# A change to a kernel

A Trainium2 kernel in raw Bass. Each change is traced through the code before it is run; then its result is given, and at the end why.

## The inputs

From the reference program:

~~~python
kernel_name = 'mk_xattn_ffn_d1_seqx_r4_f7578e'
_drawn_inputs = setup_inputs
def setup_inputs(seed: int=0):
    np.random.seed(seed)
    _w = jnp.asarray
    def _rec_inputs():
        import jax
        import jax.numpy as jnp
        _rk = jax.random.key(seed)
        x = 7.22e-05 + 1 * jax.random.normal(jax.random.fold_in(_rk, 1), (4, 512, 512), jnp.float32)
        _lenS = 512 - jax.random.randint(jax.random.fold_in(_rk, 7), (4,), 0, max(1, 512 // 4) + 1, jnp.int32)
        _lenS2 = 512 - jax.random.randint(jax.random.fold_in(_rk, 8), (4,), 0, max(1, 512 // 4) + 1, jnp.int32)
        _ctx_2048P = jax.random.normal(jax.random.fold_in(_rk, 11), (4, 16, 512), jnp.float32)
        _ctx_2048c = jax.random.dirichlet(jax.random.fold_in(_rk, 511), 0.3 * jnp.ones((16,), jnp.float32), (4, 512))
        _ctx_2048t = jnp.einsum('bsk,bkd->bsd', _ctx_2048c, _ctx_2048P)
        _ctx_2048t = _ctx_2048t * jax.lax.rsqrt(jnp.mean(jnp.square(_ctx_2048t)) + 1e-12) * 0.953939
        ctx_2048 = 4.13588e-05 + 0.999923 * (_ctx_2048t + 0.3 * jax.random.normal(jax.random.fold_in(_rk, 611), (4, 512, 512), jnp.float32))
        return (x, ctx_2048)
    x, ctx_2048 = _rec_inputs()
    def _L0_xattn_setup():
        import jax, jax.numpy as jnp
        import numpy as np
        N_HEAD = 8
        ALPHA = 5.0
        EPS = 1e-12
        def _l2norm(x, axis):
            n = jnp.sqrt(jnp.sum(x * x, axis=axis, keepdims=True))
            return x / jnp.maximum(n, EPS)
        key = jax.random.key(seed)
        kq, kk, kv = jax.random.split(key, 3)
        B, D, T = (4, 256, 512)
        q = jax.random.normal(kq, (B, D, T), dtype=jnp.float32)
        k = jax.random.normal(kk, (B, D, T), dtype=jnp.float32)
        v = jax.random.normal(kv, (B, D, T), dtype=jnp.float32)
        return {'q': q, 'k': k, 'v': v}
    _L0_xattn_all = _L0_xattn_setup()
    _L0_xattn_in = {k: v for k, v in _L0_xattn_all.items() if k in ()}
    del _L0_xattn_all
    def _L0_ffn_setup():
        import jax, jax.numpy as jnp
        import numpy as np
        B, T, D, E, H = (4, 512, 512, 4, 2048)
        TOPK = 2
        CAPACITY_FACTOR = 1
        key = jax.random.key(seed)
        k0, k1, k2, k3 = jax.random.split(key, 4)
        x = jax.random.normal(k0, (B, T, D), dtype=jnp.float32)
        Wg = jax.random.normal(k1, (D, E), dtype=jnp.float32) * 0.02
        bg = jnp.zeros((E,), dtype=jnp.float32)
        W1 = jax.random.normal(k2, (E, D, H), dtype=jnp.float32) * (1.0 / np.sqrt(D))
        W2 = jax.random.normal(k3, (E, H, D), dtype=jnp.float32) * (1.0 / np.sqrt(H))
        return {'x': x, 'Wg': Wg, 'bg': bg, 'W1': W1, 'W2': W2}
    _L0_ffn_all = _L0_ffn_setup()
    _L0_ffn_in = {k: v for k, v in _L0_ffn_all.items() if k in ('Wg', 'bg', 'W1', 'W2')}
    del _L0_ffn_all
    return {'x': x, 'ctx_2048': ctx_2048, 'L0_ffn_Wg': _L0_ffn_in['Wg'], 'L0_ffn_bg': _L0_ffn_in['bg'], 'L0_ffn_W1': _L0_ffn_in['W1'], 'L0_ffn_W2': _L0_ffn_in['W2']}
def setup_inputs(seed=0):
    import zlib
    import numpy as np
    out = dict(_drawn_inputs(seed))
    spreads = {'L0_ffn_bg': (0.0, 0.1)}
    factors = {}
    for name, (base, spread) in spreads.items():
        noise = np.random.default_rng([zlib.crc32(name.encode()), seed]).standard_normal(out[name].shape)
        drawn = base * np.exp(spread * noise) if base else spread * noise
        out[name] = jnp.asarray(drawn.astype(out[name].dtype))
    for name, factor in factors.items():
        out[name] = (out[name] * factor).astype(out[name].dtype)
    return out
~~~

## The kernel

This version passes the check below. Parts that the changes do not touch are left out, as marked.

~~~python
from contextlib import ExitStack
import concourse.bass as bass
from concourse import mybir
F32 = mybir.dt.float32
F32R = mybir.dt.float32r
BF16 = mybir.dt.bfloat16
I32 = mybir.dt.int32
U32 = mybir.dt.uint32
ALU = mybir.AluOpType
ACT = mybir.ActivationFunctionType
AX_X = mybir.AxisListType.X
P = 128
B, S, D = 4, 512, 512
HEADS = 8
DH = S // HEADS
ALPHA = 5.0
NORM_EPS2 = 1e-24
LN_EPS = 1e-5
N_TOK = B * S
UNITS = N_TOK // P
TT = D // P
E, H = 4, 2048
CAP = N_TOK // E
ST = CAP // P
KD = D // P
MT = H // P
CHUNK_M = 2
CHUNKS = MT // CHUNK_M
RAW_BUFS, SPLIT_BUFS = 2, 4
AHEAD = 2
XT_AT = 8
CW = CHUNK_M * P
HALF = KD * CW
KEY_LO, KEY_RANGE, WAYS, ROUNDS = -32.0, 64.0, 32, 6
KEY_CLAMP = 16.64
KEY_OUT = -128.0
NO_SLOT = 4096.0
SIGNS = N_TOK // 2
QUARTERS = 4
PAY = 3
NO_TOKEN = 2.0 * N_TOK
EARLY = UNITS - 2
NARROW = 64
REP = NARROW // 2
C_IDENT, C_BEFORE, C_ONES, C_BLOCK, C_IOTA = (P * n for n in range(5))
C_KVEC = 5 * P
C_PICK = C_KVEC + 1
C_TOK = C_PICK + E
C_TIE = C_TOK + UNITS
C_OFFD = C_TIE + E * E
C_RESET = C_OFFD + E * E
C_ALL = C_RESET + E * 2 * UNITS
def constants():
# ... lines 54 to 58 left out
    c[:, C_ONES:C_ONES + P] = 1
    c[:, C_BLOCK:C_BLOCK + P] = p[:, None] // WAYS == p[None, :] // WAYS
    c[:, C_IOTA:C_IOTA + P] = p[None, :]
    c[:, C_KVEC] = p % WAYS + 1
    c[:, C_PICK:C_PICK + E] = p[:, None] == WAYS * np.arange(E)[None, :]
    c[:, C_TOK:C_TOK + UNITS] = p[:, None] + P * np.arange(UNITS)[None, :] - NO_TOKEN
    i, j = np.divmod(np.arange(E * E), E)
# ... lines 66 to 69 left out
def xattn_moe_kernel(nc, x, ctx_in, Wg, bg, W1, W2, consts, out):
# ... lines 71 to 73 left out
    x2n_dram = nc.dram_tensor("x2n_dram", (N_TOK, D), F32, kind="Internal").ap()
    with ExitStack() as stack:
        def sem(name):
            return stack.enter_context(nc.semaphore(name))
        def keep(name, shape, dt=F32):
            return stack.enter_context(nc.sbuf_tensor(name, shape, dt))
        cst = keep("cst", [P, C_ALL])
        wg = keep("wg", [P, KD, NARROW])
        wg_e = keep("wg_e", [P, KD, E])
# ... lines 83 to 94 left out
        key = keep("key", [P, UNITS, E])
        key_b = keep("key_b", [P, UNITS, E])
        other = keep("other", [P, UNITS, E])
        clamped = keep("clamped", [P, UNITS, E])
        key_w = keep("key_w", [P, UNITS, E, WAYS])
        thr = keep("thr", [P, 1])
        low = keep("low", [P, 1])
        count = keep("count", [P, 1])
        enough = keep("enough", [P, 1], BF16)
        junk = keep("junk", [P, N_TOK - SIGNS], BF16)
        junk_a = keep("junk_a", [P, SIGNS], BF16)
        excess = keep("excess", [P, 1])
        twice = keep("twice", [P, 1])
        twice0 = keep("twice0", [P, 1])
        n_next = keep("n_next", [P, 1])
        low_new = keep("low_new", [P, 1])
        high = keep("high", [P, 1])
        lowpick = keep("lowpick", [P, 2, E])
        t_low = keep("t_low", [P, E])
        t_high = keep("t_high", [P, E])
        mask = keep("mask", [P, E, 2, UNITS], BF16)
        before_b = keep("before_b", [P, P], BF16)
        ones_b = keep("ones_b", [P, P], BF16)
        block_b = keep("block_b", [P, P], BF16)
        thr_base = keep("thr_base", [P, 1])
        count0 = keep("count0", [P, 1])
        p_hi = keep("p_hi", [P, UNITS, E], F32R)
        p_lo = keep("p_lo", [P, UNITS, E], F32R)
# ... lines 123 to 132 left out
        prob_all = keep("prob_all", [P, E, ST])
        credit = keep("credit", [P, 1])
        ident = cst[:, C_IDENT:C_IDENT + P]
        with ExitStack() as phase:
            def att(name, shape, dt=F32):
                return phase.enter_context(nc.sbuf_tensor(name, shape, dt))
# ... lines 139 to 170 left out
        with ExitStack() as phase:
            def ffn(name, shape, dt=F32):
                return phase.enter_context(nc.sbuf_tensor(name, shape, dt))
# ... lines 174 to 181 left out
        four = stack.enter_context(nc.psum_tensor("four", [P, 4, 512], F32))
        two = [stack.enter_context(nc.psum_tensor(f"two{n}", [P, 512], F32)) for n in range(2)]
        bank_t = stack.enter_context(nc.psum_tensor("bank_t", [P, 512], F32))
        bank_m = stack.enter_context(nc.psum_tensor("bank_m", [P, 512], F32))
# ... lines 186 to 242 left out
        step = sem("step")
# ... lines 244 to 247 left out
        thr_done = sem("thr_done")
        signs_done = sem("signs_done")
        enough_done = sem("enough_done")
        n_ready = sem("n_ready")
# ... lines 252 to 257 left out
        found_ready = sem("found_ready")
        idx_done = sem("idx_done")
        prob_done = sem("prob_done")
# ... lines 261 to 273 left out
        y_done = sem("y_done")
        scattered = sem("scattered")
        block = stack.enter_context(nc.Block())
        def number(u):
            return 2 * u[0] + u[1]
        def after(u):
            return (u[0], 1) if u[1] == 0 else (u[0] + 1, 0)
        def before(u):
            return (u[0], 0) if u[1] == 1 else (u[0] - 1, 1)
        def run_units(engine, unit):
            last = UNITS // 2 - 1
            unit((0, 0), 0, 3)
            unit((0, 1), 1, 3)
            unit((1, 0), 2, 3)
            with engine.Fori(1, last - 1) as h:
                unit((h, 1), 3, 3)
                unit((h + 1, 0), 3, 3)
            unit((last - 1, 1), 3, 2)
            unit((last, 0), 3, 1)
            unit((last, 1), 3, 0)
        def run_experts(engine, expert):
            with engine.Fori(0, E - 1) as e:
                expert(e, False)
            expert(E - 1, True)
        def raw_halves(n):
            return (raw[n][:, 0:HALF].rearrange("p (k c) -> p k c", k=KD),
                    raw[n][:, HALF:2 * HALF].rearrange("p (m d) -> p m d", m=CHUNK_M))
        @block.sync
        def _(sp):
            def load_x(u):
                n = number(u)
                sp.dma_start(x_all[:, bass.ds(n, 1), :],
                             x_rows[bass.ds(n * P, P), :].rearrange("p (a d) -> p a d", a=1)
                             ).then_inc(x_in[u[1]], 16)
            def load_c(u):
                sp.dma_start(c_sb[u[1]][:, :], c_rows[bass.ds(number(u) * P, P), :]).then_inc(c_in[u[1]], 16)
            def load_chunk(e, c):
                n = c % RAW_BUFS
                up, down = raw_halves(n)
                sp.dma_start(up, W1[bass.ds(e, 1), :, c * CW:(c + 1) * CW]
                             .rearrange("a (k p) c -> p (a k) c", p=P)).then_inc(raw_in[n], 16)
                sp.dma_start(down, W2[bass.ds(e, 1), c * CW:(c + 1) * CW, :]
                             .rearrange("a (m p) d -> p (a m) d", p=P)).then_inc(raw_in[n], 16)
            load_x((0, 0))
            load_c((0, 0))
            sp.dma_start(ident, consts[:, C_IDENT:C_IDENT + P]).then_inc(ident_in, 16)
            sp.dma_start(cst[:, C_BEFORE:], consts[:, C_BEFORE:]).then_inc(cst_in, 16)
            sp.dma_start(wg_e[:, :, :], Wg.rearrange("(k p) e -> p k e", p=P)).then_inc(wg_in, 16)
            load_x((0, 1))
            load_c((0, 1))
            sp.dma_start(bgb[:, :], bg.rearrange("(a e) -> a e", a=1).broadcast_to([P, E])).then_inc(bg_in, 16)
            def store_unit(u):
                n = number(u)
                sp.wait_ge(x2_done, n + 1)
                sp.dma_start(out_rows[bass.ds(n * P, P), :].rearrange("p (a d) -> p a d", a=1),
                             x_all[:, bass.ds(n, 1), :]).then_inc(x2_stored, 16)
                sp.wait_ge(x2n_done, n + 1)
                sp.dma_start(x2n_dram[bass.ds(n * P, P), :], x2n[u[1]][:, :]).then_inc(x2n_stored[u[1]], 16)
            def load_next(u):
                n = number(u)
                sp.wait_ge(xn_done, n - 1)
                load_x(u)
                sp.wait_ge(k_split, n - 1)
                sp.wait_ge(v_ready, n - 1)
                load_c(u)
# ... lines 339 to 353 left out
            def expert(e, last):
                for c in range(CHUNKS):
                    k = c + RAW_BUFS
                    if last and k >= CHUNKS:
                        break
                    sp.wait_ge(wlo_done, e * CHUNKS + c + 1)
                    load_chunk(e if k < CHUNKS else e + 1, k % CHUNKS)
# ... lines 361 to 366 left out
        def _(pool):
            def inv_sqrt(dst, src, n):
                return nc.gpsimd.tensor_tensor(dst, src, power[:, 0:n], ALU.pow)
# ... lines 370 to 373 left out
            def prepare(u):
                pool.wait_ge(var_done, number(u) + 1)
                inv_sqrt(rstd[:, :], var_e[:, :], 1).then_inc(rstd_done, 1)
            def query_norms(u):
                pool.wait_ge(ssq_floor, number(u) + 1)
                inv_sqrt(rnorm[u[1]][:, 1, :, :].rearrange("p t h -> p (t h)"), ss_max[:, 8:16], 8
                         ).then_inc(rq_done, 1)
            def key_norms(u):
                pool.wait_ge(ssk_floor, number(u) + 1)
                inv_sqrt(rnorm[u[1]][:, 0, :, :].rearrange("p t h -> p (t h)"), ss_max[:, 0:8], 8
                         ).then_inc(rk_done, 1)
            def key_remainders(u, prepared):
# ... lines 386 to 391 left out
                for h in range(2):
# ... lines 393 to 395 left out
                    nc.gpsimd.tensor_tensor(k_hl[h][u[1]][DH * (1 - h):DH * (2 - h), :], c_sb[u[1]][ch, :],
                                                   k_hl[h][u[1]][ch, :].bitcast(F32), ALU.subtract
                                                   ).then_inc(k_split if h else k_half, 1)
                pool.wait_ge(k_split, n + 1)
            def finish(u):
                n = number(u)
                pool.wait_ge(var2_done, n + 1)
                inv_sqrt(rstd2[:, :], var2_e[:, :], 1).then_inc(rstd2_done, 1)
# ... lines 404 to 410 left out
            def unit(u, behind, ahead):
                if ahead:
                    key_remainders(after(u), ahead > 1)
                    if behind:
                        pool.wait_ge(exp_done, TT * number(u))
                    key_norms(after(u))
                if behind:
                    finish(before(u))
                if ahead > 1:
                    query_norms(after(after(u)))
                if ahead > 2:
                    prepare(after(after(after(u))))
            run_units(pool, unit)
            def first_low(c):
                pool.wait_ge(whi_done, c + 1)
                nc.gpsimd.tensor_tensor(w_lo[c][:, :], raw[c][:, :], w_hi[c][:, :].bitcast(F32), ALU.subtract
                                        ).then_inc(wlo_done, 1)
# ... lines 428 to 437 left out
            def gather_x(e):
                pool.wait_ge(idx_done, e + 1)
                for t in range(ST):
                    nc.gpsimd.indirect_dma_start(
                        x_got[:, t, :], None, x2n_dram,
                        bass.IndirectOffsetOnAxis(idx_all[:, e, t:t + 1], 0),
                        bounds_check=N_TOK - 1, oob_is_err=False).then_inc(x_gathered[t], 16)
            gather_x(0)
            for e in range(E):
# ... lines 447 to 451 left out
                for t in range(ST):
                    nc.gpsimd.indirect_dma_start(
                        o_got[:, t, :], None, out_rows,
                        bass.IndirectOffsetOnAxis(idx_all[:, e, t:t + 1], 0),
                        bounds_check=N_TOK - 1, oob_is_err=False).then_inc(o_gathered, 16)
                for t in range(ST):
                    pool.wait_ge(y_done, ST * (e + 1) + t + 1)
                    nc.gpsimd.indirect_dma_start(
                        out_rows, bass.IndirectOffsetOnAxis(idx_all[:, e, t:t + 1], 0), o_got[:, t, :], None,
                        bounds_check=N_TOK - 1, oob_is_err=False).then_inc(scattered, 16)
        @block.scalar
        def _(act):
            def square_queries(u, reused):
                n = number(u)
                act.wait_ge(xt_done, n + 1)
                if reused:
                    act.wait_ge(ssq_done, n)
                nc.scalar.activation(x_sq[:, :], bank_m[:, :], ACT.Square).then_inc(xsq_done, 1)
            def take_v(u, behind):
                n = number(u)
                act.wait_ge(v_ready, n + 1)
                if behind > 1:
                    act.wait_ge(pv_done, TT * (n - 1))
                nc.scalar.activation(v_t[u[1]][:, :, 0:4:3, :],
                                     bank_t[:, :].rearrange("p (t h d) -> p t h d", t=TT, h=2),
                                     ACT.Copy).then_inc(v_taken, 1)
                if behind:
                    act.wait_ge(ssk_done, n)
                nc.scalar.activation(c_sq[:, :], bank_t[:, :], ACT.Square).then_inc(csq_done, 1)
            def round_keys(u, reused):
                n = number(u)
                act.wait_ge(c_in[u[1]], 16 * (u[0] + 1))
                if reused:
                    act.wait_ge(scores_ready, TT * (n - 1))
                for h in range(2):
                    ch = slice(DH * h, DH * (h + 1))
                    last = nc.scalar.activation(k_hl[h][u[1]][ch, :], c_sb[u[1]][ch, :], ACT.Copy)
                last.then_inc(khi_done, 1)
            def repeat_queries(u):
                act.wait_ge(q_done, number(u) + 1)
                for h in range(2):
                    last = nc.scalar.activation(q_hh[h][u[1]][DH * (1 - h):DH * (2 - h), :],
                                                q_f[DH * h:DH * (h + 1), :], ACT.Copy)
                last.then_inc(q_twice, 1)
            def exponentials(u, t, reused):
                g = TT * number(u) + t
                act.wait_ge(scores_ready, g + 1)
                if reused:
                    act.wait_ge(pv_done, g - 1)
                for h in range(2):
                    last = nc.scalar.activation(prob[h][t % 2][:, :], s_ps[:, 2 * (t % 2) + h, :], ACT.Exp,
                                                scale=rnorm[u[1]][:, 0, t, h:h + 1])
                last.then_inc(exp_done, 1)
            def take_o(u, reused):
                n = number(u)
                act.wait_ge(pv_done, TT * (n + 1))
                if reused:
                    act.wait_ge(on_done, n)
                nc.scalar.activation(p_sum[0:DH, :], o_ps[0][DH:P, :], ACT.Copy)
                nc.scalar.activation(o_sb[0:DH, :], o_ps[0][0:DH, :], ACT.Copy).then_inc(o_taken[0], 1)
                nc.scalar.activation(p_sum[DH:P, :], o_ps[1][0:DH, :], ACT.Copy).then_inc(sum_taken, 1)
                nc.scalar.activation(o_sb[DH:P, :], o_ps[1][DH:P, :], ACT.Copy).then_inc(o_taken[1], 1)
            def take_x2t(u):
                act.wait_ge(x2t_ready, number(u) + 1)
                nc.scalar.activation(x2n_t[:, :, :], bank_t[:, :].rearrange("p (k t) -> p k t", k=KD),
                                     ACT.Copy).then_inc(x2t_taken, 1)
# ... lines 518 to 545 left out
            def split_hi(e, c):
                act.wait_ge(raw_in[c % RAW_BUFS], 32 * ((CHUNKS // RAW_BUFS) * e + c // RAW_BUFS + 1))
                nc.scalar.activation(w_hi[c % SPLIT_BUFS][:, :], raw[c % RAW_BUFS][:, :], ACT.Copy
                                     ).then_inc(whi_done, 1)
            for c in range(AHEAD):
                split_hi(0, c)
            def count_signs(r):
                act.wait_ge(thr_done, r + 1)
                nc.scalar.activation(junk_a[:, :], four_flat[:, 0:SIGNS], ACT.Sign, scale=-1.0, bias=thr[:, 0:1],
                                     accum_out=excess[:, :]).then_inc(signs_done, 1)
            act.wait_ge(key_t, 1)
            count_signs(0)
# ... lines 558 to 567 left out
            def expert(e, last):
                for m in range(MT):
                    n = MT * e + m
                    act.wait_ge(z_ready, n + 1)
                    nc.scalar.activation(h_f[m % 2][:, :], z_ps[m % 2][:, :], ACT.Gelu)
                    nc.scalar.activation(h_hi[m % 2][:, :], z_ps[m % 2][:, :], ACT.Gelu).then_inc(gelu_done, 1)
                    if m % CHUNK_M == 0:
                        c = m // CHUNK_M + AHEAD
                        if c < CHUNKS:
                            split_hi(e, c)
                        elif not last:
                            split_hi(e + 1, c - CHUNKS)
            run_experts(act, expert)
        @block.vector
        def _(dve):
            def statistics(u):
                n = number(u)
                dve.wait_ge(x_in[u[1]], 16 * (u[0] + 1))
                nc.vector.bn_stats(stats[:, :], x_all[:, bass.ds(n, 1), :].rearrange("p a d -> p (a d)")
                                   ).then_inc(bn_done, 1)
                dve.wait_ge(bn_done, n + 1)
                nc.vector.memset(pad[:, :], 0.0)
                nc.vector.bn_aggr(mv[:, :], stats[:, :]).then_inc(mv_done, 1)
                dve.wait_ge(mv_done, n + 1)
                nc.vector.tensor_scalar(var_e[:, :], mv[:, 1:2], LN_EPS, None, ALU.add).then_inc(var_done, 1)
            def normalize(u):
                n = number(u)
                dve.wait_ge(rstd_done, n + 1)
                nc.vector.tensor_scalar(x_norm[:, :], x_all[:, bass.ds(n, 1), :].rearrange("p a d -> p (a d)"),
                                        mv[:, 0:1], rstd[:, 0:1], ALU.subtract, ALU.mult).then_inc(xn_done, 1)
            def sum_query_squares(u):
                n = number(u)
                dve.wait_ge(xsq_done, n + 1)
                nc.vector.tensor_reduce(ss[:, 8:16], x_sq[:, :].rearrange("p (g d) -> p g d", d=DH), AX_X,
                                        ALU.add).then_inc(ssq_done, 1)
                dve.wait_ge(ssq_done, n + 1)
                nc.vector.tensor_scalar(ss_max[:, 8:16], ss[:, 8:16], NORM_EPS2, None, ALU.max
                                        ).then_inc(ssq_floor, 1)
            def sum_key_squares(u):
                n = number(u)
                dve.wait_ge(csq_done, n + 1)
                nc.vector.tensor_reduce(ss[:, 0:8], c_sq[:, :].rearrange("p (g d) -> p g d", d=DH), AX_X,
                                        ALU.add).then_inc(ssk_done, 1)
                dve.wait_ge(ssk_done, n + 1)
                nc.vector.tensor_scalar(ss_max[:, 0:8], ss[:, 0:8], NORM_EPS2, None, ALU.max
                                        ).then_inc(ssk_floor, 1)
            def take_logits(u):
                n = number(u)
                dve.wait_ge(logit_ready, n + 1)
                nc.vector.tensor_tensor(logits[:, bass.ds(n, 1), :].rearrange("p a e -> p (a e)"),
                                        bank_t[:, 0:E], bgb[:, :], ALU.add).then_inc(logit_done, 1)
# ... lines 619 to 638 left out
            def widen_queries(u):
                dve.wait_ge(rq_done, number(u) + 1)
                nc.vector.tensor_copy(wide_q[:, :, :, :], rnorm[u[1]][:, 1, :, :].unsqueeze(3)
                                      .broadcast_to([P, TT, 2, DH])).then_inc(wq_done, 1)
            def invert_sums(u):
                n = number(u)
                dve.wait_ge(sum_taken, n + 1)
                nc.vector.reciprocal(p_inv[:, :], p_sum[:, :]).then_inc(inv_done, 1)
            def residual(u):
# ... lines 648 to 650 left out
                dve.wait_ge(inv_done, n + 1)
                nc.vector.tensor_tensor(o_norm[:, :], o_sb[:, :], p_inv[:, :], ALU.mult).then_inc(on_done, 1)
                dve.wait_ge(on_done, n + 1)
                nc.vector.tensor_tensor(xu, xu, o_norm[:, :], ALU.add).then_inc(x2_done, 1)
# ... lines 655 to 662 left out
            def normalize_x2(u, reused):
                n = number(u)
                xu = x_all[:, bass.ds(n, 1), :].rearrange("p a d -> p (a d)")
                dve.wait_ge(rstd2_done, n + 1)
                if reused:
                    dve.wait_ge(x2n_stored[u[1]], 16 * u[0])
                nc.vector.tensor_scalar(x2n[u[1]][:, :], xu, mv2[:, 0:1], rstd2[:, 0:1], ALU.subtract, ALU.mult
                                        ).then_inc(x2n_done, 1)
# ... lines 671 to 680 left out
            nc.vector.tensor_copy(wg[:, :, :].rearrange("p k (r e) -> p k r e", e=E),
                                  wg_e[:, :, :].unsqueeze(2).broadcast_to([P, KD, NARROW // E, E])
                                  ).then_inc(wg_done, 1)
            nc.vector.tensor_copy(before_b[:, :], cst[:, C_BEFORE:C_BEFORE + P]).then_inc(bf_done, 1)
            nc.vector.tensor_copy(ones_b[:, :], cst[:, C_ONES:C_ONES + P]).then_inc(bf_done, 1)
            nc.vector.tensor_copy(block_b[:, :], cst[:, C_BLOCK:C_BLOCK + P]).then_inc(bf_done, 1)
            sum_query_squares((0, 1))
            statistics((1, 0))
# ... lines 689 to 709 left out
            done = [0]
            def put(ins):
                done[0] += 1
                ins.then_inc(step, 1)
            def link(ins):
                put(ins)
                dve.wait_ge(step, done[0])
            def keys_of(a, b):
                four_d = [P, b - a, E, E]
                l_j = logits[:, a:b, :].unsqueeze(2).broadcast_to(four_d)
                l_i = logits[:, a:b, :].unsqueeze(3).broadcast_to(four_d)
                tie = cst[:, C_TIE:C_TIE + E * E].rearrange("p (i j) -> p i j", i=E).unsqueeze(1).broadcast_to(four_d)
                offd = cst[:, C_OFFD:C_OFFD + E * E].rearrange("p (i j) -> p i j", i=E).unsqueeze(1).broadcast_to(four_d)
                put(nc.vector.tensor_tensor(cmp_a[:, a:b, :, :], l_j, l_i, ALU.is_gt))
                link(nc.vector.tensor_tensor(cmp_b[:, a:b, :, :], l_j, l_i, ALU.is_equal))
                link(nc.vector.tensor_tensor(cmp_b[:, a:b, :, :], cmp_b[:, a:b, :, :], tie, ALU.mult))
                link(nc.vector.tensor_tensor(cmp_a[:, a:b, :, :], cmp_a[:, a:b, :, :], cmp_b[:, a:b, :, :], ALU.add))
                link(nc.vector.tensor_reduce(rank[:, a:b, :], cmp_a[:, a:b, :, :], AX_X, ALU.add))
                link(nc.vector.scalar_tensor_tensor(al[:, a:b, :], rank[:, a:b, :], 1.5, logits[:, a:b, :],
                                                    ALU.is_lt, ALU.mult))
                put(nc.vector.tensor_scalar(key_b[:, a:b, :], rank[:, a:b, :], 1.5, KEY_OUT, ALU.is_ge, ALU.mult))
                link(nc.vector.tensor_tensor(cmp_b[:, a:b, :, :], al[:, a:b, :].unsqueeze(2).broadcast_to(four_d),
                                             offd, ALU.mult))
                link(nc.vector.tensor_reduce(other[:, a:b, :], cmp_b[:, a:b, :, :], AX_X, ALU.add))
                nc.vector.tensor_tensor(margin[:, a:b, :], logits[:, a:b, :], other[:, a:b, :], ALU.subtract
                                        ).then_inc(margin_done, 1)
                dve.wait_ge(margin_done, 1 if a == 0 else 2)
                link(nc.vector.tensor_scalar(clamped[:, a:b, :], margin[:, a:b, :], KEY_CLAMP, -KEY_CLAMP,
                                             ALU.min, ALU.max))
                link(nc.vector.tensor_tensor(key[:, a:b, :], clamped[:, a:b, :], key_b[:, a:b, :], ALU.add))
                nc.vector.tensor_copy(key_w[:, a:b, :, :], key[:, a:b, :].unsqueeze(3).broadcast_to([P, b - a, E, WAYS])
                                      ).then_inc(key_done, 1)
            dve.wait_ge(logit_done, EARLY)
            keys_of(0, EARLY)
            width = KEY_RANGE / WAYS
            want = 2.0 * (CAP - 0.5) - SIGNS
            put(nc.vector.memset(low[:, :], KEY_LO))
            nc.vector.tensor_scalar(thr[:, :], cst[:, C_KVEC:C_KVEC + 1], width, KEY_LO, ALU.mult, ALU.add
                                    ).then_inc(thr_done, 1)
            invert_sums(end)
            take_logits(before(end))
            residual(end)
            normalize_x2(end, True)
            early = EARLY * P
            dve.wait_ge(key_t, 1)
            dve.wait_ge(thr_done, 1)
            link(nc.vector.tensor_scalar(junk[:, 0:early - SIGNS], four_flat[:, SIGNS:early], thr[:, 0:1], None,
                                         ALU.is_ge, ALU.add, accum_out=count0[:, :]))
            put(nc.vector.tensor_scalar(twice0[:, :], count0[:, :], 2.0, -want, ALU.mult, ALU.add))
            take_logits(end)
            dve.wait_ge(logit_done, UNITS)
            keys_of(EARLY, UNITS)
            for r in range(ROUNDS):
                final = r == ROUNDS - 1
                if r == 0:
                    dve.wait_ge(key_t, 2)
                    link(nc.vector.tensor_scalar(junk[:, early - SIGNS:], four_flat[:, early:], thr[:, 0:1], None,
                                                 ALU.is_ge, ALU.add, accum_out=count[:, :]))
                    link(nc.vector.scalar_tensor_tensor(twice[:, :], count[:, :], 2.0, twice0[:, :],
                                                        ALU.mult, ALU.add))
                else:
                    dve.wait_ge(thr_done, r + 1)
                    link(nc.vector.tensor_scalar(junk[:, :], four_flat[:, SIGNS:], thr[:, 0:1], None,
                                                 ALU.is_ge, ALU.add, accum_out=count[:, :]))
                    link(nc.vector.tensor_scalar(twice[:, :], count[:, :], 2.0, -want, ALU.mult, ALU.add))
                dve.wait_ge(signs_done, r + 1)
                nc.vector.tensor_tensor(enough[:, :], twice[:, :], excess[:, :], ALU.is_ge).then_inc(enough_done, 1)
                if r == 0:
                    dve.wait_ge(e_neg, 1)
                    link(nc.vector.tensor_scalar(p_exp[:, :, :], p_exp[:, :, :], 1.0, None, ALU.add))
                elif r == 1:
                    link(nc.vector.reciprocal(p_sel[:, :, :], p_exp[:, :, :]))
                elif r == 2:
                    link(nc.vector.tensor_copy(p_hi[:, :, :], p_sel[:, :, :]))
                elif r == 3:
                    put(nc.vector.tensor_tensor(p_lo[:, :, :], p_sel[:, :, :], p_hi[:, :, :].bitcast(F32),
                                                ALU.subtract))
                if r < ROUNDS - 2:
                    link(nc.vector.tensor_scalar(thr_base[:, :], cst[:, C_KVEC:C_KVEC + 1], width / WAYS,
                                                 low[:, 0:1], ALU.mult, ALU.add))
                dve.wait_ge(n_ready, r + 1)
                n_enough = bank_m[:, 0:1]
                if final:
                    put(nc.vector.tensor_scalar(n_next[:, :], n_enough, 1.0, None, ALU.add))
                    link(nc.vector.scalar_tensor_tensor(low_new[:, :], n_enough, width, low[:, :],
                                                        ALU.mult, ALU.add))
                    link(nc.vector.scalar_tensor_tensor(high[:, :], n_next[:, :], width, low[:, :],
                                                        ALU.mult, ALU.add))
                elif r < ROUNDS - 2:
                    nc.vector.scalar_tensor_tensor(thr[:, :], n_enough, width, thr_base[:, :],
                                                   ALU.mult, ALU.add).then_inc(thr_done, 1)
                    link(nc.vector.scalar_tensor_tensor(low[:, :], n_enough, width, low[:, :],
                                                        ALU.mult, ALU.add))
                    width /= WAYS
                else:
                    link(nc.vector.scalar_tensor_tensor(low[:, :], n_enough, width, low[:, :],
                                                        ALU.mult, ALU.add))
                    width /= WAYS
                    nc.vector.tensor_scalar(thr[:, :], cst[:, C_KVEC:C_KVEC + 1], width, low[:, 0:1],
                                            ALU.mult, ALU.add).then_inc(thr_done, 1)
            for n, end_of in enumerate((low_new, high)):
                nc.vector.tensor_scalar(lowpick[:, n, :], cst[:, C_PICK:C_PICK + E], end_of[:, 0:1], None, ALU.mult
                                        ).then_inc(pick_done, 1)
            dve.wait_ge(t_ready, 1)
            put(nc.vector.tensor_copy(t_low[:, :], bank_t[:, 0:E]))
            link(nc.vector.tensor_copy(t_high[:, :], bank_t[:, E:2 * E]))
            three_d = [P, E, UNITS]
            key_e = key[:, :, :].rearrange("p t e -> p e t")
            put(nc.vector.tensor_tensor(ge[:, :, :], key_e, t_low[:, :].unsqueeze(2).broadcast_to(three_d),
                                        ALU.is_ge))
            link(nc.vector.tensor_tensor(mask[:, :, 0, :], key_e, t_high[:, :].unsqueeze(2).broadcast_to(three_d),
# ... lines 821 to 842 left out
            def one_hot(e, a, b):
                shape = [P, b - a, P]
                nc.vector.tensor_tensor(onehot[e % 2][:, a:b, :],
                                        cst[:, C_IOTA:C_IOTA + P].unsqueeze(1).broadcast_to(shape),
                                        s_lo[:, e, a:b].unsqueeze(2).broadcast_to(shape), ALU.is_equal
                                        ).then_inc(oh_done, 1)
            def payload(a, b):
                shape = [P, b - a, UNITS, ST]
                link(nc.vector.tensor_tensor(sel[:, a:b, :, :], s_hi[:, a:b, :].unsqueeze(3).broadcast_to(shape),
                                             cst[:, C_IOTA:C_IOTA + ST].unsqueeze(1).unsqueeze(1).broadcast_to(shape),
                                             ALU.is_equal))
                tok = cst[:, C_TOK:C_TOK + UNITS].unsqueeze(1).unsqueeze(3).broadcast_to(shape)
                hi, lo = (part[:, :, a:b].bitcast(F32).rearrange("p t e -> p e t").unsqueeze(3).broadcast_to(shape)
                          for part in (p_hi, p_lo))
                for n, what in enumerate((tok, hi, lo)):
                    nc.vector.tensor_tensor(pay[:, a:b, :, :, n], sel[:, a:b, :, :], what, ALU.mult
                                            ).then_inc(pay_done, 1)
            def slots_of(e):
                got = four[:, e, 0:ST * PAY].rearrange("p (s c) -> p s c", c=PAY)
                dve.wait_ge(found_ready, e + 1)
                nc.vector.tensor_scalar(idx_all[:, e, :], got[:, :, 0], NO_TOKEN, None, ALU.add).then_inc(idx_done, 1)
                nc.vector.tensor_reduce(prob_all[:, e, :], got[:, :, 1:PAY], AX_X, ALU.add).then_inc(prob_done, 1)
            payload(0, 1)
            for a in range(0, UNITS, UNITS // QUARTERS):
                one_hot(0, a, a + UNITS // QUARTERS)
            payload(1, E)
            one_hot(1, 0, UNITS // 2)
            slots_of(0)
            one_hot(1, UNITS // 2, UNITS)
            one_hot(2, 0, UNITS)
            slots_of(1)
            nc.vector.memset(credit[:, :], 0.0).then_inc(y_done, ST)
            def split_lo(e, c):
                n = CHUNKS * e + c
                dve.wait_ge(whi_done, n + 1)
                nc.vector.tensor_tensor(w_lo[c % SPLIT_BUFS][:, :], raw[c % RAW_BUFS][:, :],
                                        w_hi[c % SPLIT_BUFS][:, :].bitcast(F32), ALU.subtract
                                        ).then_inc(wlo_done, 1)
            def split_tokens(e, t, parity):
                g = ST * e + t
                bank = (bank_t, bank_m)[t % 2][:, :].rearrange("p (a k t) -> p a k t", a=1, k=KD)
                hi = xt_hi[:, bass.ds(parity, 1), :, t * P:(t + 1) * P]
                lo = xt_lo[:, bass.ds(parity, 1), :, t * P:(t + 1) * P]
                dve.wait_ge(xt_ready, g + 1)
                nc.vector.tensor_copy(hi, bank).then_inc(xthi_done, 1)
                dve.wait_ge(xthi_done, g + 1)
                nc.vector.tensor_tensor(lo, bank, hi.bitcast(F32), ALU.subtract).then_inc(xt_split, 1)
            for t in range(ST):
                dve.wait_ge(xthi_done, t + 1)
                nc.vector.tensor_tensor(xt_lo[:, 0, :, t * P:(t + 1) * P],
                                        (bank_t, bank_m)[t % 2][:, :].rearrange("p (k t) -> p k t", k=KD),
                                        xt_hi[:, 0, :, t * P:(t + 1) * P].bitcast(F32), ALU.subtract
                                        ).then_inc(xt_split, 1)
            dve.wait_ge(found_ready, 2)
            one_hot(3, 0, UNITS)
            slots_of(2)
            slots_of(3)
            def expert(e, last):
                for m in range(MT):
                    dve.wait_ge(gelu_done, MT * e + m + 1)
                    nc.vector.tensor_tensor(h_lo[m % 2][:, :], h_f[m % 2][:, :], h_hi[m % 2][:, :].bitcast(F32),
                                            ALU.subtract).then_inc(h_split, 1)
                    if m % CHUNK_M == 0:
                        c = m // CHUNK_M + AHEAD
                        if c < CHUNKS:
                            split_lo(e, c)
                        elif not last:
                            split_lo(e + 1, c - CHUNKS)
                    if not last and XT_AT <= m < XT_AT + ST:
                        split_tokens(e + 1, m - XT_AT, (e + 1) % 2)
                dve.wait_ge(o_gathered, 16 * ST * (e + 1))
                for t in range(ST):
                    dve.wait_ge(acc_ready, ST * e + t + 1)
                    nc.vector.scalar_tensor_tensor(o_got[:, t, :], acc_ps[:, t, :], prob_all[:, bass.ds(e, 1), t],
                                                   o_got[:, t, :], ALU.mult, ALU.add).then_inc(y_done, 1)
            run_experts(dve, expert)
        @block.tensor
        def _(pe):
            def transpose_queries(u):
                pe.wait_ge(xn_done, number(u) + 1)
                for t in range(TT):
                    last = nc.tensor.transpose(bank_m[:, t * P:(t + 1) * P], x_norm[:, t * P:(t + 1) * P], ident)
                last.then_inc(xt_done, 1)
            def values(u):
                pe.wait_ge(c_in[u[1]], 16 * (u[0] + 1))
                for t in range(TT):
                    last = nc.tensor.transpose(bank_t[:, t * P:(t + 1) * P], c_sb[u[1]][:, t * P:(t + 1) * P],
                                               ident)
                last.then_inc(v_ready, 1)
            def spread_queries(u):
                pe.wait_ge(wq_done, number(u) + 1)
                for t in range(TT):
                    last = nc.tensor.transpose(bank_m[:, t * P:(t + 1) * P],
                                               wide_q[:, t, :, :].rearrange("p h d -> p (h d)"), ident)
                last.then_inc(rq_ready, 1)
            def scores(u, t, reused):
                if reused:
                    pe.wait_ge(exp_done, TT * number(u) + t - 1)
                for h in range(2):
                    ch = slice(DH * h, DH * (h + 1))
                    keys = slice(t * P, (t + 1) * P)
                    bank = s_ps[:, 2 * (t % 2) + h, :]
                    nc.tensor.matmul(bank, k_hl[h][u[1]][:, keys], q_hh[h][u[1]][:, :], start=True, stop=False)
                    last = nc.tensor.matmul(bank, k_hl[h][u[1]][ch, keys], q_lo[u[1]][ch, :], start=False, stop=True)
                last.then_inc(scores_ready, 1)
            def weighted_values(u, t, reused=False):
                pe.wait_ge(exp_done, TT * number(u) + t + 1)
                for h in range(2):
                    if reused:
                        pe.wait_ge(o_taken[h], number(u))
                    last = nc.tensor.matmul(o_ps[h][:, :], v_t[u[1]][:, t, 2 * h:2 * h + 2, :]
                                            .rearrange("p a d -> p (a d)"), prob[h][t % 2][:, :],
                                            start=(t == 0), stop=(t == TT - 1))
                last.then_inc(pv_done, 1)
            def transpose_x2(u):
                pe.wait_ge(x2n_done, number(u) + 1)
                for k in range(KD):
                    last = nc.tensor.transpose(bank_t[:, k * P:(k + 1) * P], x2n[u[1]][:, k * P:(k + 1) * P],
                                               ident)
                last.then_inc(x2t_ready, 1)
            def router_logits(u):
                pe.wait_ge(x2t_taken, number(u) + 1)
                for k in range(KD):
                    last = nc.tensor.matmul(bank_t[:, 0:NARROW], x2n_t[:, k, :], wg[:, k, :],
                                            start=(k == 0), stop=(k == KD - 1))
                last.then_inc(logit_ready, 1)
# ... lines 969 to 1016 left out
            def transpose_keys(a, b, part):
                pe.wait_ge(key_done, part)
                for t in range(a, b):
                    last = nc.tensor.transpose(four[:, t // 4, (t % 4) * P:(t % 4 + 1) * P],
                                               key_w[:, t, :, :].rearrange("p e w -> p (e w)"), ident)
                last.then_inc(key_t, 1)
# ... lines 1023 to 1030 left out
            transpose_keys(EARLY, UNITS, 2)
            for r in range(ROUNDS):
                pe.wait_ge(enough_done, r + 1)
                nc.tensor.matmul(bank_m[:, 0:1], block_b[:, :], enough[:, :], start=True, stop=True
                                 ).then_inc(n_ready, 1)
            pe.wait_ge(pick_done, 2)
            nc.tensor.matmul(bank_t[:, 0:2 * E], cst[:, C_ONES:C_ONES + P],
                             lowpick[:, :, :].rearrange("p n e -> p (n e)"), start=True, stop=True
                             ).then_inc(t_ready, 1)
            pe.wait_ge(mask_done, 1)
            flat = E * 2 * UNITS
            mask_flat = mask[:, :, :, :].rearrange("p e g t -> p (e g t)")
            nc.tensor.matmul(two[0][:, flat:2 * flat], ones_b[:, :], mask_flat, start=True, stop=True)
            nc.tensor.matmul(two[0][:, 0:flat], before_b[:, :], mask_flat, start=True, stop=True
                             ).then_inc(pre_ready, 1)
            def find(e):
                pe.wait_ge(pay_done, PAY if e == 0 else 2 * PAY)
                parts = (QUARTERS, 2, 1, 1)
                for t in range(UNITS):
                    if t % (UNITS // parts[e]) == 0:
                        pe.wait_ge(oh_done, sum(parts[:e]) + t // (UNITS // parts[e]) + 1)
                    last = nc.tensor.matmul(four[:, e, 0:ST * PAY], onehot[e % 2][:, t, :],
                                            pay[:, e, t, :, :].rearrange("p s c -> p (s c)"),
                                            start=(t == 0), stop=(t == UNITS - 1))
                last.then_inc(found_ready, 1)
            def transpose_tokens(t):
                bank = (bank_t, bank_m)[t % 2]
                for k in range(KD):
                    last = nc.tensor.transpose(bank[:, k * P:(k + 1) * P], x_got[:, t, k * P:(k + 1) * P], ident)
                last.then_inc(xt_ready, 1)
            def up(e, m, parity):
                pe.wait_ge(wlo_done, CHUNKS * e + m // CHUNK_M + 1)
                c, z = (m // CHUNK_M) % SPLIT_BUFS, z_ps[m % 2]
                for k in range(KD):
                    w = slice(k * CW + (m % CHUNK_M) * P, k * CW + (m % CHUNK_M + 1) * P)
                    x_h = xt_hi[:, bass.ds(parity, 1), k, :].rearrange("p a t -> p (a t)")
                    x_l = xt_lo[:, bass.ds(parity, 1), k, :].rearrange("p a t -> p (a t)")
                    nc.tensor.matmul(z[:, :], w_hi[c][:, w], x_h, start=(k == 0), stop=False)
                    nc.tensor.matmul(z[:, :], w_hi[c][:, w], x_l, start=False, stop=False)
                    last = nc.tensor.matmul(z[:, :], w_lo[c][:, w], x_h, start=False, stop=(k == KD - 1))
                last.then_inc(z_ready, 1)
            def down(e, m):
# ... lines 1073 to 1075 left out
                for t in range(ST):
                    if m == 0:
                        pe.wait_ge(y_done, ST * e + t + 1)
                    h = slice(t * P, (t + 1) * P)
                    nc.tensor.matmul(acc_ps[:, t, :], h_hi[m % 2][:, h], w_hi[c][:, w],
                                     start=(m == 0), stop=False)
                    nc.tensor.matmul(acc_ps[:, t, :], h_hi[m % 2][:, h], w_lo[c][:, w], start=False, stop=False)
                    last = nc.tensor.matmul(acc_ps[:, t, :], h_lo[m % 2][:, h], w_hi[c][:, w], start=False,
                                            stop=(m == MT - 1))
                    if m == MT - 1:
                        last.then_inc(acc_ready, 1)
            find(0)
            find(1)
            for t in range(ST):
                pe.wait_ge(x_gathered[t], 16)
                if t >= 2:
                    pe.wait_ge(xt_split, t - 1)
                transpose_tokens(t)
            pe.wait_ge(xt_split, ST)
            up(0, 0, 0)
            find(2)
            find(3)
            pe.wait_ge(prob_done, E)
            def expert(e, last):
                for m in range(MT):
                    if m < MT - 1:
                        up(e, m + 1, e % 2)
                    elif not last:
                        pe.wait_ge(xt_split, ST * (e + 2))
                        up(e + 1, 0, (e + 1) % 2)
                    down(e, m)
                    if not last and XT_AT <= m < XT_AT + ST:
                        pe.wait_ge(x_gathered[m - XT_AT], 16 * (e + 2))
                        pe.wait_ge(xt_split, ST * (e + 1) + m - XT_AT - 1)
                        transpose_tokens(m - XT_AT)
            run_experts(pe, expert)
_INS = ["x", "ctx_2048", "L0_ffn_Wg", "L0_ffn_bg", "L0_ffn_W1", "L0_ffn_W2"]
def kernel(**inputs):
# ... lines 1114 to 1118 left out
    for name, a in [(n, np.ascontiguousarray(inputs[n])) for n in _INS] + [("consts", constants())]:
        arrays[f"in_{name}"] = a
        args.append(nc.dram_tensor(f"in_{name}", a.shape, F32, kind="ExternalInput").ap())
    out = nc.dram_tensor("out_0", (B, S, D), F32, kind="ExternalOutput").ap()
# ... lines 1123 to 1126 left out
~~~

## The check

Each version is built for the chip and then run in the instruction-level simulator with its race detector on. The run must end, and the outputs must be finite and agree with the reference within bounds. A version can fail by a data race, a semaphore race, a deadlock, NaN or inf, wrong values, a read of memory that it has not written, or a refusal by the build. The simulator fills memory that was never written with NaN and refuses most reads of bytes that still belong to an earlier tile.

## Change 1, to the kernel above

~~~diff
--- before.py
+++ after.py
@@ -35,7 +35,7 @@
 KEY_CLAMP = 16.64
 KEY_OUT = -128.0
 NO_SLOT = 4096.0
-SIGNS = N_TOK // 2
+SIGNS = 2 * CAP
 QUARTERS = 4
 PAY = 3
 NO_TOKEN = 2.0 * N_TOK
@@ -104,8 +104,7 @@
         junk = keep("junk", [P, N_TOK - SIGNS], BF16)
         junk_a = keep("junk_a", [P, SIGNS], BF16)
         excess = keep("excess", [P, 1])
-        twice = keep("twice", [P, 1])
-        twice0 = keep("twice0", [P, 1])
+        rest0 = keep("rest0", [P, 1])
         n_next = keep("n_next", [P, 1])
         low_new = keep("low_new", [P, 1])
         high = keep("high", [P, 1])
@@ -742,7 +741,6 @@
             dve.wait_ge(logit_done, EARLY)
             keys_of(0, EARLY)
             width = KEY_RANGE / WAYS
-            want = 2.0 * (CAP - 0.5) - SIGNS
             put(nc.vector.memset(low[:, :], KEY_LO))
             nc.vector.tensor_scalar(thr[:, :], cst[:, C_KVEC:C_KVEC + 1], width, KEY_LO, ALU.mult, ALU.add
                                     ).then_inc(thr_done, 1)
@@ -755,7 +753,8 @@
             dve.wait_ge(thr_done, 1)
             link(nc.vector.tensor_scalar(junk[:, 0:early - SIGNS], four_flat[:, SIGNS:early], thr[:, 0:1], None,
                                          ALU.is_ge, ALU.add, accum_out=count0[:, :]))
-            put(nc.vector.tensor_scalar(twice0[:, :], count0[:, :], 2.0, -want, ALU.mult, ALU.add))
+            dve.wait_ge(signs_done, 1)
+            put(nc.vector.scalar_tensor_tensor(rest0[:, :], count0[:, :], -2.0, excess[:, :], ALU.mult, ALU.add))
             take_logits(end)
             dve.wait_ge(logit_done, UNITS)
             keys_of(EARLY, UNITS)
@@ -765,15 +764,16 @@
                     dve.wait_ge(key_t, 2)
                     link(nc.vector.tensor_scalar(junk[:, early - SIGNS:], four_flat[:, early:], thr[:, 0:1], None,
                                                  ALU.is_ge, ALU.add, accum_out=count[:, :]))
-                    link(nc.vector.scalar_tensor_tensor(twice[:, :], count[:, :], 2.0, twice0[:, :],
-                                                        ALU.mult, ALU.add))
                 else:
                     dve.wait_ge(thr_done, r + 1)
                     link(nc.vector.tensor_scalar(junk[:, :], four_flat[:, SIGNS:], thr[:, 0:1], None,
                                                  ALU.is_ge, ALU.add, accum_out=count[:, :]))
-                    link(nc.vector.tensor_scalar(twice[:, :], count[:, :], 2.0, -want, ALU.mult, ALU.add))
                 dve.wait_ge(signs_done, r + 1)
-                nc.vector.tensor_tensor(enough[:, :], twice[:, :], excess[:, :], ALU.is_ge).then_inc(enough_done, 1)
+                nc.vector.scalar_tensor_tensor(enough[:, :], count[:, :], 2.0, (excess if r else rest0)[:, :],
+                                               ALU.mult, ALU.is_ge).then_inc(enough_done, 1)
+                if r < ROUNDS - 2:
+                    put(nc.vector.tensor_scalar(thr_base[:, :], cst[:, C_KVEC:C_KVEC + 1], width / WAYS,
+                                                low[:, 0:1], ALU.mult, ALU.add))
                 if r == 0:
                     dve.wait_ge(e_neg, 1)
                     link(nc.vector.tensor_scalar(p_exp[:, :, :], p_exp[:, :, :], 1.0, None, ALU.add))
@@ -784,9 +784,6 @@
                 elif r == 3:
                     put(nc.vector.tensor_tensor(p_lo[:, :, :], p_sel[:, :, :], p_hi[:, :, :].bitcast(F32),
                                                 ALU.subtract))
-                if r < ROUNDS - 2:
-                    link(nc.vector.tensor_scalar(thr_base[:, :], cst[:, C_KVEC:C_KVEC + 1], width / WAYS,
-                                                 low[:, 0:1], ALU.mult, ALU.add))
                 dve.wait_ge(n_ready, r + 1)
                 n_enough = bank_m[:, 0:1]
                 if final:
@@ -871,7 +868,6 @@
             one_hot(1, UNITS // 2, UNITS)
             one_hot(2, 0, UNITS)
             slots_of(1)
-            nc.vector.memset(credit[:, :], 0.0).then_inc(y_done, ST)
             def split_lo(e, c):
                 n = CHUNKS * e + c
                 dve.wait_ge(whi_done, n + 1)
@@ -897,6 +893,7 @@
             one_hot(3, 0, UNITS)
             slots_of(2)
             slots_of(3)
+            nc.vector.memset(credit[:, :], 0.0).then_inc(y_done, ST)
             def expert(e, last):
                 for m in range(MT):
                     dve.wait_ge(gelu_done, MT * e + m + 1)
@@ -1043,16 +1040,17 @@
             nc.tensor.matmul(two[0][:, flat:2 * flat], ones_b[:, :], mask_flat, start=True, stop=True)
             nc.tensor.matmul(two[0][:, 0:flat], before_b[:, :], mask_flat, start=True, stop=True
                              ).then_inc(pre_ready, 1)
-            def find(e):
+            def find(e, a=0, b=UNITS):
                 pe.wait_ge(pay_done, PAY if e == 0 else 2 * PAY)
                 parts = (QUARTERS, 2, 1, 1)
-                for t in range(UNITS):
+                for t in range(a, b):
                     if t % (UNITS // parts[e]) == 0:
                         pe.wait_ge(oh_done, sum(parts[:e]) + t // (UNITS // parts[e]) + 1)
                     last = nc.tensor.matmul(four[:, e, 0:ST * PAY], onehot[e % 2][:, t, :],
                                             pay[:, e, t, :, :].rearrange("p s c -> p (s c)"),
                                             start=(t == 0), stop=(t == UNITS - 1))
-                last.then_inc(found_ready, 1)
+                if b == UNITS:
+                    last.then_inc(found_ready, 1)
             def transpose_tokens(t):
                 bank = (bank_t, bank_m)[t % 2]
                 for k in range(KD):
@@ -1091,11 +1089,11 @@
                 if t >= 2:
                     pe.wait_ge(xt_split, t - 1)
                 transpose_tokens(t)
+            find(2, 0, UNITS // 2)
             pe.wait_ge(xt_split, ST)
             up(0, 0, 0)
-            find(2)
+            find(2, UNITS // 2, UNITS)
             find(3)
-            pe.wait_ge(prob_done, E)
             def expert(e, last):
                 for m in range(MT):
                     if m < MT - 1:
~~~

### Trace

1. Hunks in diff order.
   - `SIGNS = 2 * CAP`: the width of `junk`, `junk_a` and the `four_flat` slices.
   - `twice` and `twice0` go; `rest0` [P,1] arrives. `want` goes.
   - After the early count: a new `signs_done` wait, and `rest0` from `count0` and `excess`.
   - Round body: `enough` now comes straight from `count`, with `rest0` at r = 0 and `excess` later.
   - `thr_base` moves from after the `p_*` branch (as `link`) to before it (as `put`).
   - The `credit` memset with `y_done` += 4 moves from after `slots_of(1)` to after `slots_of(3)`.
   - `find` takes a range; `find(2)` is split around `up(0, 0, 0)`; `pe.wait_ge(prob_done, E)` goes.

2. Sizes. N_TOK = 2048 and CAP = 512, so SIGNS is 1024 both before and after. `junk` and `junk_a` keep their shapes. `early` = 14*128 = 1792, so the early slice is 1024:1792 and `junk[:, 768:]` matches `four_flat[:, 1792:]`. Nothing moves.

3. Is dropping `want` sound? It was 2*511.5 - 1024 = -1, so the old test was 2*count + 1 >= excess. Without a key equal to the threshold, excess = 1024 - 2*g, where g is the number in the first half at or above it, and is therefore even. The new test 2*count >= excess gives the same truth value. One exact tie in the sign half makes excess odd, and the new test refuses a total of exactly 512. The final `high` is then the tied value. The slot arithmetic that follows is partly left out (lines 821 to 842). Such a case needs a key exactly on the grid at the boundary. No wrong value follows from the printed lines.

4. Round 0: `rest0` = -2*count0 + excess, and the test 2*count >= rest0 equals 2*(count + count0) >= excess. `count0` was written under `link`, and `excess` is awaited by `signs_done` >= 1. `rest0` itself is only a `put`, but the links in `keys_of(EARLY, UNITS)` wait on the full `step` count before `enough` reads it. Both instructions take one [P,1] tensor input each side from partition 0 of SBUF, and `enough` was BF16 before. These are legal.

5. Can the new `signs_done` wait close a cycle? `count_signs(0)` needs `key_t` 1 and `thr_done` 1. `thr_done` 1 is issued earlier on the vector queue, and `key_t` 1 is already awaited there. The printed scalar lines before it (`split_hi(0, c)`) need only raw loads. Lines 518 to 545 are left out and are not guessed at. No cycle in what is printed.

6. Can `excess` be overwritten while `rest0` or `enough` reads it? `count_signs(1)` waits `thr_done` 2, which is incremented by an instruction behind `n_ready` 1, hence behind `enough` of round 0. `rest0` is behind several completed links by then. The same chain protects `count` and `enough` in each later round.

7. `thr_base` next. Its inputs are `low` and `width / WAYS`; `low` was updated under `link` in the previous round, and `width` has not yet been divided in this one. The value is right. The overwrite of the previous `thr_base` is behind `wait_ge(thr_done, r + 1)`, incremented by its reader.

8. Which wait now covers the read of `thr_base` in `scalar_tensor_tensor(thr[:, :], n_enough, width, thr_base[:, :], ...)`? ROUNDS = 6, so the write exists for r = 0..3.
   - r = 0: `put(thr_base)`, then `link` on `p_exp`; it waits `step` for every counted increment, `thr_base` included. Ordered.
   - r = 1: `link(reciprocal)` does the same. Ordered.
   - r = 2: `link(tensor_copy(p_hi))` does the same. Ordered.
   - r = 3: `put(thr_base)`, then `put(nc.vector.tensor_tensor(p_lo...))`. No wait on `step` is emitted. Then `dve.wait_ge(n_ready, 4)`, then the read.

9. Does `n_ready` 4 cover it? The matmul that increments it waits `enough_done` 4, incremented by `enough`, which is issued before `thr_base`. So `n_ready` 4 says nothing about `thr_base`. `thr_done` is not awaited again before this read, and no other wait stands between. In the version before, `link(thr_base)` came after `put(p_lo)` and covered both.

10. Does queue order suffice? The Trainium skill, on VectorE's DRAIN, states that it does not make a same-engine read after write safe and that a semaphore is needed. It also reports that one intervening DVE op removed the stale read on silicon, and `p_lo` intervenes here. That makes stale data unlikely, but it supplies no semaphore ordering to a race detector. The kernel itself shows the demanded discipline: `put(n_next)`, `link(low_new)`, `link(high)`. There `high` reads `n_next` and `low`, not `low_new`, so with an op in between the wait is still kept for `n_next`. The round-3 read of `thr_base` stays unordered.

11. `y_done` and `prob_done`. PE `down(0, 0)` starts writing `acc_ps` after `y_done` >= 1, and that increment now comes from a memset behind `slots_of(3)`. ScalarE and VectorE queues are strict FIFO, and the kernel already lets a last instruction's increment stand for earlier ones (`last.then_inc(khi_done, 1)`). So the reads of `four` and the writes of `prob_all` precede it, and `acc_ready` carries them back to the vector reader. The removed `prob_done` wait is replaced. Nothing before `slots_of(3)` waits on an initial `y_done` credit, and `find(3)` is issued before `down`, so there is no cycle.

12. `find(2, 0, 8)` waits `oh_done` 4 + 2 + 0 + 1 = 7, provided by `one_hot(2, 0, UNITS)`, which needs only `slots_of(0)` before it. It writes bank 2 of `four`, while `slots_of(1)` reads bank 1. The second half, t = 8..15, carries start=False, stop=True at 15 and one `found_ready`. `up(0, 0, 0)` in between targets `z_ps`, whose definition is left out; that call preceded `find(2)` while `four` already held results 0 and 1. `find(3)` waits `oh_done` 8, and `one_hot(3)` waits `found_ready` 2, already given. This closes.

13. Weighing. Numbers, semaphore counts and the PE reordering hold. The one open place is round 3, where `thr_base` is written under `put`, followed by another `put`, and read with no wait on `step`. It is present on every schedule. The forecast is a data race on `thr_base` between two vector instructions; the doubt is whether the detector accepts an intervening instruction as ordering.

Verdict before the run: it fails with a data race (chance of passing: 17 in 100).

### Result

The version failed with a data race.

~~~text
RaceCondition: Single-core race (core 0)
READ(thr_base) without proper synchronization with prior op WRITE(thr_base) which is DVE instruction #455, but this READ is only synchronized with DVE instructions through #454.
Prior Instruction I-1852 : DVE TensorScalarPtr out=[dt.float32@thr_base_set:[[1, 128], [1, 1]]] in=[dt.float32@cst_set+640:[[821, 128], [1, 1]], 0.0000019073486328125, dt.float32@low_set:[[1, 128], [1, 1]]] op0=AluOpType.mult reverse0=False op1=AluOpType.add reverse1=False apply_transpose=False is_tensor_scalar_addr=False is_scalar_tensor_tensor=False is_tensor_tensor_scan=False negate_second_output=False  update:S[step]++1
Current Instruction I-1855 : DVE TensorScalarPtr wait:S[n_ready]>=4 out=[dt.float32@thr_set:[[1, 128], [1, 1]]] in=[dt.float32@bank_m_set:[[512, 128], [1, 1]], 0.00006103515625, dt.float32@thr_base_set:[[1, 128], [1, 1]]] op0=AluOpType.mult reverse0=False op1=AluOpType.add reverse1=False apply_transpose=False is_tensor_scalar_addr=False is_scalar_tensor_tensor=True is_tensor_tensor_scan=False negate_second_output=False  update:S[thr_done]++1
~~~

## Trying a fix

Steps 8 to 10 found it. DVE #455 is the `thr_base` write, scalar 0.0000019073486328125 (2/32^4: r = 3); I-1855 reads behind `n_ready` 4, reaching #454, likely `enough`. Making `p_lo` a `link` supplies the missing `step` wait and keeps the early write.

~~~diff
--- before.py
+++ after.py
@@ -783,5 +783,5 @@
                     link(nc.vector.tensor_copy(p_hi[:, :, :], p_sel[:, :, :]))
                 elif r == 3:
-                    put(nc.vector.tensor_tensor(p_lo[:, :, :], p_sel[:, :, :], p_hi[:, :, :].bitcast(F32),
+                    link(nc.vector.tensor_tensor(p_lo[:, :, :], p_sel[:, :, :], p_hi[:, :, :].bitcast(F32),
                                                 ALU.subtract))
                 dve.wait_ge(n_ready, r + 1)
~~~

With `link`, `p_lo` still increments `step` once, and the wait counts both it and `thr_base`, so the round-3 read is ordered as in rounds 0 to 2. No count or buffer changes, and the wait needs only work on the vector queue. What remains is a fault hidden behind the first: the moved `y_done` credit, the dropped `prob_done` wait and the split `find(2)` come later in the run. Steps 11 and 12 found those sound. Chance of passing: 88 in 100.

The patched version passed the check.

The run confirms that the `step` wait of `link` on `p_lo` orders the round-3 read; the patched version was not run on a chip. It cures the fault and keeps the early `thr_base` write. It gives up the unwaited `p_lo`; the kernel before the change also had such a wait, one instruction later. A `link` on `thr_base` itself would also serve. No hunk was tested alone.

## Why change 1 failed

The deciding rule is in the Trainium skill's page "VectorE: DVE Perf Modes": queue order and DRAIN do not make a same-engine read after write safe. Before the change, the `link` on `thr_base` after `put(p_lo)` protected round 3. The page's trn2 measurement with one intervening op, on other instructions, suggests that a chip would probably read the right value. It is no ordering guarantee.

The trace in hindsight. Steps 8 and 9 decided it, and both hold. The result settles the doubt left in steps 10 and 13: the checker does not accept an intervening vector instruction as ordering. Step 5 (the scalar lines before `count_signs(0)`), step 3 (the slot arithmetic), step 11 (`acc_ps` and the left-out lines of the Pool engine and of `down`) and step 12 (`z_ps`) rested partly on left-out lines. The patched version's pass, with the change's other edits kept, supports their closings in the simulator, but the print does not show whether it exercises the exact tie of step 3.

To carry over. When a same-engine write is moved or turned from a waited `link` into a `put`, list for every loop round which later wait covers it before its read. A round with no wait or explicit drain between the two that covers the write leaves the read unordered, and a wait whose chain starts at an instruction issued before the write does not cover it.
